# A change to a kernel

A Trainium2 kernel in Tile. Each change is traced through the code before it is run; then its result is given, and at the end why.

## The inputs

From the reference program:

~~~python
kernel_name = 'mk_seq_preln_d1_jaxref_r4_86b858'
def setup_inputs(seed: int=0):
    np.random.seed(seed)
    _w = jnp.asarray
    def _L0_attn_setup():
        import math
        import jax, jax.numpy as jnp
        import numpy as np
        N_EMBD = 256
        N_HEAD = 16
        HEAD_DIM = N_EMBD // N_HEAD
        def alibi_slopes(n_heads):
            start = 2.0 ** (-2.0 ** (-(math.log2(n_heads) - 3)))
            return np.array([start * start ** i for i in range(n_heads)], dtype=np.float32)
        key = jax.random.key(seed)
        k1, k2, k3 = jax.random.split(key, 3)
        B, T, C = (2, 512, N_EMBD)
        x = jax.random.normal(k1, (B, T, C), dtype=jnp.float32)
        w_attn = jax.random.normal(k2, (3 * C, C), dtype=jnp.float32) * (1.0 / math.sqrt(C))
        w_proj = jax.random.normal(k3, (C, C), dtype=jnp.float32) * (1.0 / math.sqrt(C))
        return {'x': x, 'w_attn': w_attn, 'w_proj': w_proj}
    _L0_attn_in = _L0_attn_setup()
    def _L0_ffn_setup():
        import jax, jax.numpy as jnp
        import numpy as np
        H = 16
        E = 8
        EPS = 1e-05
        def _layernorm(x, g, b):
            mu = jnp.mean(x, axis=-1, keepdims=True)
            var = jnp.mean(jnp.square(x - mu), axis=-1, keepdims=True)
            return (x - mu) * jax.lax.rsqrt(var + EPS) * g + b
        key = jax.random.key(seed)
        T, B, C = (256, 8, 256)
        ks = jax.random.split(key, 12)
        s = 0.02
        return {'x': jax.random.normal(ks[0], (T, B, C), jnp.float32), 'in_proj_w': jax.random.normal(ks[1], (3 * C, C), jnp.float32) * s, 'in_proj_b': jnp.zeros((3 * C,), jnp.float32), 'out_w': jax.random.normal(ks[2], (C, C), jnp.float32) * s, 'out_b': jnp.zeros((C,), jnp.float32), 'ln1_g': jnp.ones((C,), jnp.float32), 'ln1_b': jnp.zeros((C,), jnp.float32), 'router_w': jax.random.normal(ks[3], (E, C), jnp.float32) * s, 'router_b': jnp.zeros((E,), jnp.float32), 'w1': jax.random.normal(ks[4], (E, C, C), jnp.float32) * s, 'b1': jnp.zeros((E, C), jnp.float32), 'w2': jax.random.normal(ks[5], (E, C, C), jnp.float32) * s, 'b2': jnp.zeros((E, C), jnp.float32), 'ln2_g': jnp.ones((C,), jnp.float32), 'ln2_b': jnp.zeros((C,), jnp.float32)}
    _L0_ffn_in = _L0_ffn_setup()
    _d = {'L0_attn_x': _L0_attn_in['x'], 'L0_attn_w_attn': _L0_attn_in['w_attn'], 'L0_attn_w_proj': _L0_attn_in['w_proj'], 'L0_ffn_in_proj_w': _L0_ffn_in['in_proj_w'], 'L0_ffn_in_proj_b': _L0_ffn_in['in_proj_b'], 'L0_ffn_out_w': _L0_ffn_in['out_w'], 'L0_ffn_out_b': _L0_ffn_in['out_b'], 'L0_ffn_ln1_g': _L0_ffn_in['ln1_g'], 'L0_ffn_ln1_b': _L0_ffn_in['ln1_b'], 'L0_ffn_router_w': _L0_ffn_in['router_w'], 'L0_ffn_router_b': _L0_ffn_in['router_b'], 'L0_ffn_w1': _L0_ffn_in['w1'], 'L0_ffn_b1': _L0_ffn_in['b1'], 'L0_ffn_w2': _L0_ffn_in['w2'], 'L0_ffn_b2': _L0_ffn_in['b2'], 'L0_ffn_ln2_g': _L0_ffn_in['ln2_g'], 'L0_ffn_ln2_b': _L0_ffn_in['ln2_b']}
    _x0 = _d['L0_attn_x']
    _d['L0_attn_x'] = jax.random.normal(jax.random.fold_in(jax.random.key(seed), 1), (4, 1024, 256), dtype=_x0.dtype)
    del _x0
    return _d
~~~

## The kernel

This version passes the check below. Parts that the changes do not touch are left out, as marked.

~~~python
import math
from contextlib import ExitStack
import concourse.bass as bass
import concourse.tile as tile
from concourse import mybir
from concourse._compat import with_exitstack
F32 = mybir.dt.float32
BF16 = mybir.dt.bfloat16
I32 = mybir.dt.int32
AF = mybir.ActivationFunctionType
ALU = mybir.AluOpType
AX = mybir.AxisListType
PSUM = bass.MemoryType.PSUM
P = 128
B, T, C = 4, 1024, 256
H, D, E = 16, 16, 8
S = 32
G = H // 4
NT = T // P
CC = C // P
QC = 512
EPS = 1e-5
W = 256
PC = W // P
NC = T // W
VD = D + 1
VS = (H - 1) * VD + S + 1
FIRST = (0, 1, 2, 3, 4, 5)
N_COLUMNS = NT * B
N_FIRST = -(-(len(FIRST) * B * P - (E - 1) * (P - 1)) // P)
N_TILES = N_COLUMNS + E - 2
NOWHERE = 1 << 20
STEEP = -400.0
MASKED = -1e30
LEAST, MOST = 1e-15, 1e15
X_BUFS = 10
N_PROBS = 7
TURNED = 2
EARLY = 0
N_OWN = 4
# ... lines 41 to 47 stand in the diff
EXP_ZERO = -126 * math.log(2.0)
IDENT, MASK_Q, MASK_K, K_ROWS, SLOPES, Q_ROW, IOTA, EARLIER = (
    0, P, 2 * P, 3 * P, 3 * P + T, 3 * P + T + G, 3 * P + T + G + 1, 3 * P + T + G + 1 + E,
)
N_CONST = EARLIER + E * E
B_IN, B_OUT, G1, B1, G2, B2, RB = 0, 3 * C, 4 * C, 5 * C, 6 * C, 7 * C, 8 * C
N_ROWS = 8 * C + E
@with_exitstack
def general_layer(ctx: ExitStack, tc: tile.TileContext, x, wq, wk, wv, wp, w_in, w_out, w_r,
               w1, b1, w2, b2, rows, consts, pick, out):
    nc = tc.nc
    pool = lambda name, bufs, **k: tc.tile_pool(name=name, bufs=bufs, **k)
    keep = ctx.enter_context(pool("keep", 1))
    small = ctx.enter_context(pool("small", 4))
    con = keep.tile([P, N_CONST], F32, tag="con", name="con")
    xs = [keep.tile([P, NT, C], F32, tag=f"x{b}", name=f"x{b}") for b in range(B)]
    x_in = lambda b: x[b].rearrange("(n p) c -> p n c", p=P)
    half = NT // 2
    nc.sync.dma_start(xs[0][:, :half], x_in(0)[:, :half])
    nc.scalar.dma_start(con, consts)
    nc.sync.dma_start(xs[0][:, half:], x_in(0)[:, half:])
    first = ExitStack()
    pad = first.enter_context(pool("pad", 1))
    def load(name, src, shape, engine=nc.sync, into=keep):
        t = into.tile(shape, F32, tag=name, name=name)
        engine.dma_start(t, src)
        return t
    wq_sb = load("wq", wq, [P, CC, G * P], nc.scalar, pad)
    wk_sb = load("wk", wk, [P, CC, G * P], nc.scalar, pad)
    wv_sb = load("wv", wv, [P, CC, C], nc.scalar, pad)
    for b in range(1, B):
        nc.sync.dma_start(xs[b], x_in(b))
    wp_sb = load("wp", wp, [P, CC, C], into=pad)
    w_in_sb = load("w_in", w_in, [P, CC, 3 * C])
    w_out_sb = load("w_out", w_out, [P, CC, C])
    w_r_sb = load("w_r", w_r, [P, CC, E])
    b1_sb = load("b1", b1, [P, E * CC])
    b2_sb = load("b2", b2, [E, C])
    pick_sb = load("pick", pick, [E, E * P])
    row_sb = load("rows", rows.partition_broadcast(P), [P, N_ROWS])
    ident = con[:, IDENT:IDENT + P]
    bf = keep.tile([P, 3 * P], BF16, tag="bf", name="bf")
    nc.vector.tensor_copy(bf, con[:, IDENT:IDENT + 3 * P])
    ident_bf, mask_q, mask_k = (bf[:, i * P:(i + 1) * P] for i in range(3))
    k_rows = con[:, K_ROWS:K_ROWS + T]
    pick_bf = keep.tile([E, E * P], BF16, tag="pick_bf", name="pick_bf")
    nc.vector.tensor_copy(pick_bf, pick_sb)
    eps = keep.tile([P, 1], F32, tag="eps", name="eps")
    nc.gpsimd.memset(eps, EPS)
    def row(at, n=C):
        return row_sb[:, at:at + n]
    def normalised(dst, src, n, name):
        stats = small.tile([P, NT, 6], F32, tag="stats", name=f"stats_{name}")
        mv = small.tile([P, NT, 2], F32, tag="mv", name=f"mv_{name}")
        rstd = small.tile([P, NT], F32, tag="rstd", name=f"rstd_{name}")
        for i in range(n):
            nc.vector.bn_stats(stats[:, i], src(i))
            nc.vector.bn_aggr(mv[:, i], stats[:, i])
        nc.scalar.activation(rstd[:, :n], mv[:, :n, 1], AF.Sqrt, bias=eps)
        nc.vector.reciprocal(rstd[:, :n], rstd[:, :n])
        for i in range(n):
            nc.vector.tensor_scalar(
                dst(i), src(i), mv[:, i, 0:1], rstd[:, i:i + 1], ALU.subtract, ALU.mult
            )
    def flipped(dst, src, psum, tag, name, copy):
        for cc in range(CC):
            pt = psum.tile([P, QC], F32, tag=tag, name=f"{name}_{cc}")
            for i in range(4):
                nc.tensor.transpose(
                    pt[:, i * P:(i + 1) * P], src[:, i, cc * P:(cc + 1) * P], ident
                )
            copy(dst[:, cc], pt)
    with first as part:
# ... lines 121 to 127 left out
        for n in range(2):
# ... lines 129 to 131 left out
            values.append(v)
            m = pad.tile([P, NT, P], F32, tag=f"low{n}", name=f"low{n}")
            nc.gpsimd.memset(m, 0.0)
            lowest.append(m)
        turned, ready = {}, {}
# ... lines 137 to 163 left out
        def largest(b, g):
# ... lines 165 to 168 left out
            for hf in range(T // QC):
                at = slice(hf * QC, (hf + 1) * QC)
                for w, t in ((wq_sb, qt), (wk_sb, kt)):
# ... lines 172 to 177 left out
                    if t is qt:
# ... lines 179 to 190 left out
            for i in range(NT):
                for c in range(i // half + 1):
                    own = c == i // half
                    width = (i % half + 1) * P if own else QC
                    for pair in range(2):
                        ps = ps_s.tile([P, 2, QC], F32, tag="s", name=f"sq_{name}")
                        for j in range(2):
                            r = slice((2 * pair + j) * S, (2 * pair + j + 1) * S)
                            nc.tensor.matmul(
                                ps[:, j, :width], qt[r, i * P:(i + 1) * P],
                                kt[r, c * QC:c * QC + width], start=True, stop=not own,
                            )
                        for j in range(2 if own else 0):
                            nc.tensor.matmul(
                                ps[:, j, width - P:width], ident_bf, mask_q,
                                start=False, stop=True,
                            )
                        nc.vector.tensor_reduce(
                            part_low[:, c, i, 2 * pair:2 * pair + 2], ps[:, :, :width],
# ... lines 210 to 226 left out
            ready[b, g] = qt, kt
        def attend(b, g, ys):
            qt, kt = ready.pop((b, g))
            vt = values[b % 2]
            name = f"{b}_{g}"
            for c in range(T // QC):
# ... lines 233 to 241 left out
                waiting = []
                for kb in range(n_k):
                    own = kb >= half * c
                    off = (kb - half * c) * P if own else 0
                    for pair in range(2):
                        ps = ps_s.tile([P, 2, QC], F32, tag="s", name=f"sk_{name}")
                        for j in range(2):
                            r = slice((2 * pair + j) * S, (2 * pair + j + 1) * S)
                            nc.tensor.matmul(
                                ps[:, j, off:], kt[r, kb * P:(kb + 1) * P],
                                qt[r, c * QC + off:(c + 1) * QC], start=True, stop=not own,
                            )
                        for j in range(2 if own else 0):
                            nc.tensor.matmul(
                                ps[:, j, off:off + P], ident_bf, mask_k, start=False, stop=True
                            )
                        pt = probs.tile([P, 2, QC], F32, tag="p", name=f"p_{name}")
                        nc.scalar.activation(pt[:, :, off:], ps[:, :, off:], AF.Exp)
                        waiting.append((kb, off, pair, pt))
                        if len(waiting) > 2:
                            weigh(*waiting.pop(0))
                    yield
                for w in waiting:
# ... lines 265 to 301 left out
        def steps(gen, n):
            for _ in range(n):
                if next(gen, gen) is gen:
# ... lines 305 to 317 left out
    with ExitStack() as part:
# ... lines 319 to 330 left out
        def wide(a):
            return a.unsqueeze(1).to_broadcast([P, B] + list(a.shape)[1:])
        state = [dict() for _ in range(NT)]
        def front(i):
# ... lines 335 to 339 left out
            nc.gpsimd.tensor_tensor(u, u, wide(row(B_OUT)), ALU.add)
# ... lines 341 to 352 left out
            for t in range(B):
                pr = act.tile([P, B, C], F32, tag="pr", name=f"pr_{i}_{t}")
                nc.gpsimd.tensor_tensor(pr, wide(qkv[:, t, 0:C]), qkv[:, :, C:2 * C], ALU.mult)
# ... lines 356 to 393 left out
            nc.gpsimd.tensor_tensor(h, h, wide(row(G1)), ALU.mult)
            nc.gpsimd.tensor_tensor(h, h, wide(row(B1)), ALU.add)
# ... lines 396 to 408 left out
            nc.vector.tensor_tensor(
                key, pm[:, :B * E].rearrange("p (t e) -> p t e", e=E), wide(row(RB, E)), ALU.add
# ... lines 411 to 414 left out
            before = act.tile([P, B, E, E], F32, tag="before", name=f"before_{i}", bufs=1)
# ... lines 416 to 421 left out
            nc.vector.tensor_tensor(
                flat(equal), flat(equal), wide(con[:, EARLIER:EARLIER + E * E]), ALU.mult
# ... lines 424 to 427 left out
            iota = wide(con[:, IOTA:IOTA + E])
# ... lines 429 to 444 left out
        def experts(i):
# ... lines 446 to 448 left out
            for e in range(E):
# ... lines 450 to 465 left out
                st["he"].append(he)
# ... lines 467 to 483 left out
            nc.gpsimd.tensor_tensor(o, o, wide(row(G2)), ALU.mult)
            nc.gpsimd.tensor_tensor(o, o, wide(row(B2)), ALU.add)
# ... lines 486 to 491 left out
        for _ in front(0):
            pass
        for i in range(NT):
            nxt = front(i + 1) if i + 1 < NT else iter(())
            for n, _ in enumerate(experts(i)):
                if n % 3 == 0:
                    next(nxt, None)
# ... lines 499 to 501 left out
def fast_layer(ctx: ExitStack, tc: tile.TileContext, odd, x, wq, wk, wv, wp, w_in, w_out, w_r,
# ... lines 503 to 506 left out
    small = ctx.enter_context(pool("small", 4))
# ... lines 508 to 525 left out
    def bank(name):
        return ps_m.tile([P, QC], F32, tag="m", name=name)
# ... lines 528 to 563 left out
    for k, at in enumerate((G1, B1, B_OUT, B_IN + 2 * C)):
        nc.sync.dma_start(columns[:, k], rows[at:at + C].rearrange("(c p) -> p c", p=P))
    row_sb = load("rows", rows[G1:].partition_broadcast(P), [P, N_ROWS - G1])
    def row(at, n=C):
        return row_sb[:, at - G1:at - G1 + n]
    def wide(a):
        return a.unsqueeze(1).to_broadcast([P, B] + list(a.shape)[1:])
# ... lines 571 to 602 left out
    slots = [const(f"slots{g}", [P, W + T], into=pad) for g in range(G)]
    def key_rows(g, lo, hi, engine):
# ... lines 605 to 607 left out
        if g == 0:
            for i in range(lo // P, hi // P):
                late = slots[g][:, W + i * P + P // 2:W + (i + 1) * P]
                engine.tensor_scalar(late, late, at_block[:, i:i + 1], None, ALU.add)
# ... lines 612 to 626 left out
        stats, mv, _ = tiles
# ... lines 628 to 630 left out
        _, mv, rstd = tiles
# ... lines 632 to 634 left out
        tiles = norm_tiles(name, tag)
# ... lines 636 to 659 left out
    y_of, r_of = (
        [
            dram.tile(shape + [size * P], F32, tag=f"{name}_{u}", name=f"{name}_{u}")
            for u, (n, i, size) in enumerate(units)
# ... lines 664 to 667 left out
    sums, at = [], 0
    for n, i, size in units:
        sums.append(all_sums[:, at:at + size * H])
        at += size * H
    wqk = const("wqk", [P, 2, CC, C], into=pad)
    held = {}
# ... lines 674 to 684 left out
    def turn(n):
        xn = held.pop(("xn", n))
        xt = act.tile([P, CC, W], F32, tag="xt", name=f"xt_{n}", bufs=2)
        pm = bank(f"xtp_{n}")
# ... lines 689 to 696 left out
    def project_qk(n, half):
        c, b = batches[n]
        xt = held["xt", n]
        pm = bank(f"qkp_{n}_{half}")
# ... lines 701 to 716 left out
    def value(n):
        c, b = batches[n]
        xt, vt = held.pop(("xt", n)), values[b % 2]
        pm = bank(f"vp_{n}")
# ... lines 721 to 733 left out
        n, i, _ = units[u]
# ... lines 735 to 739 left out
        n, i, _ = units[u]
# ... lines 741 to 755 left out
        some = QC // (size * P)
# ... lines 757 to 763 left out
    def score(u, g, r):
# ... lines 765 to 769 left out
        ps = [ps_s.tile([P, 2, QC], F32, tag="s", name=f"sk_{name}_{k}") for k in range(2)]
        width = 0
        for kb, off in blocks_of(u, r):
            to = width + size * P - off
            for h in range(4):
                rows_ = slice(h * S, (h + 1) * S)
                nc.tensor.matmul(
                    ps[h // 2][:, h % 2, width:to],
# ... lines 778 to 781 left out
        for pair in range(2):
            pt = probs.tile([P, 2, QC], F32, tag="p", name=f"p_{name}_{pair}")
            nc.scalar.activation(
                pt[:, :, :width], ps[pair][:, :, :width], AF.Exp, scale=1.0 / math.sqrt(D)
            )
            pts.append(pt)
# ... lines 788 to 797 left out
    def weigh(u, g, r, pts):
# ... lines 799 to 805 left out
        elif r == 0 and last:
            held["pv"] = bank(f"pv_{u}_{g}").rearrange("p (g w) -> p g w", w=W)
        pv = held["pv"][:, g % 2, :size * P]
        at_p = 0
        for k, (kb, off) in enumerate(blocks_of(u, r)):
# ... lines 811 to 852 left out
        some = P // D
# ... lines 854 to 865 left out
        at = xs[batches[n]][:, i:i + size].rearrange("p n c -> p (n c)")
        nc.vector.tensor_tensor(at, at, pm[:, :size * C], ALU.add)
    def project(u):
        yc, _ = held.pop(("y", u))
        pm = bank(f"op_{u}")
# ... lines 871 to 880 left out
        at = slice(j * S, (j + 1) * S)
        nc.gpsimd.tensor_copy(slot_sum[at, at], at_row[at].to_broadcast([S, S]))
    def load_slotted():
        held["wp"] = []
        for pair in range(G // 2):
# ... lines 886 to 892 left out
            held["wp"].append(w)
    def normalise(g):
# ... lines 895 to 897 left out
        pm = bank(f"sum_{g}")[:, :P]
        nc.tensor.matmul(pm, slot_sum, yt, start=True, stop=True)
        nc.vector.reciprocal(yn, pm)
        nc.vector.tensor_tensor(yn, yn, yt, ALU.mult)
    def project_slots():
        pm = bank(f"op_{last_unit}")
# ... lines 904 to 909 left out
    def numbered(name, shape, pattern, up=0, base=0, dtype=F32, into=keep):
        n = const(name + "_i", shape, I32, into)
        nc.gpsimd.iota(n, pattern=pattern, base=base, channel_multiplier=up)
        if dtype is I32:
# ... lines 914 to 918 left out
    ones_bf = const("ones_bf", [P, P], BF16)
# ... lines 920 to 926 left out
    def prepare():
        nc.vector.tensor_scalar(lower, mask, -1.0, None, ALU.is_lt)
        nc.vector.memset(ones_bf, 1.0)
# ... lines 930 to 934 left out
    class Routing:
        def __init__(self):
            self.placed = 0
        def prepare(self):
# ... lines 939 to 947 left out
            self.by_128, self.left, self.tile_of, self.late = (
                const(name, [P, N_COLUMNS]) for name in ("by_128", "left", "tile_of", "late")
# ... lines 950 to 978 left out
        def count_first(self):
            pm = bank("counts")
            nc.tensor.matmul(pm[:, :E], ones_bf, self.so_far, start=True, stop=True)
# ... lines 982 to 992 left out
        def count_all(self, hot):
            self.all = bank("counts_all")[:, :E]
            for k, of_one in enumerate([self.so_far] + [hot[:, t] for t in range(B)]):
                nc.tensor.matmul(self.all, ones_bf, of_one, start=k == 0, stop=k == B)
# ... lines 997 to 1013 left out
        def tabulate_first(self):
# ... lines 1015 to 1022 left out
            tile_of, late_, by = (a[:, :n] for a in (self.tile_of, self.late, self.by_128))
# ... lines 1024 to 1037 left out
        def prepare_rest(self, stage):
            n = len(FIRST) * B
            if stage == 0:
                tile_of, late_ = self.tile_of[:, :n], self.late[:, :n]
# ... lines 1042 to 1049 left out
            else:
# ... lines 1051 to 1053 left out
                self.spread(late["at_place"][:, :B], n, n + B)
        def tabulate_rest(self):
# ... lines 1056 to 1062 left out
            rest = const("rest", [P, E])
            nc.vector.tensor_tensor(rest, tiles, self.tiles, ALU.subtract)
            until = const("until1", [P, E])
            nc.vector.tensor_tensor_scan(until, one_e, rest, 0.0, ALU.mult, ALU.add)
# ... lines 1067 to 1089 left out
        def tabulate(self, n, first, end, tile_of, whose):
# ... lines 1091 to 1118 left out
            if n == 0:
                who = table("who_f", [P, 3, n_tiles])
                yield "D", 1.2
                pm = bank("who_first")[:, :3 * n_tiles].rearrange("p (a n) -> p a n", n=n_tiles)
# ... lines 1123 to 1128 left out
            else:
                at_place, n_first = late["at_place"], len(FIRST) * B
                self.spread(at_place[:, B:], N_COLUMNS - B, N_COLUMNS)
                pm = bank("who")[:, :3 * n_tiles].rearrange("p (a n) -> p a n", n=n_tiles)
# ... lines 1133 to 1172 left out
            tables.append(t)
# ... lines 1174 to 1179 left out
    def prepare_biases(stage):
        if stage == 0:
# ... lines 1182 to 1186 left out
            b2_rows = fact.tile([E, C], F32, tag="before", name="b2_rows")
            nc.scalar.dma_start(b2_rows, b2)
            b_row = fact.tile([1, 2 * C], F32, tag="u", name="b_row", bufs=2)
            for k, at in enumerate((B_IN, B_OUT)):
# ... lines 1191 to 1199 left out
        if three is out_bf:
            nc.vector.tensor_tensor(src, src, router["passed"][0:1, :C], ALU.add)
        n, width = src.shape
        rest = fact.tile([n, width], F32, tag="pr", name="rest", bufs=2)
        nc.vector.tensor_copy(rest, src)
        pieces = fact.tile([n, 3, width], BF16, tag="turned", name="pieces", bufs=TURNED)
        for k in range(3):
            nc.vector.tensor_copy(pieces[:, k], rest)
            nc.sync.dma_start(three[k * n:(k + 1) * n, :width], pieces[:, k])
            if k < 2:
                nc.vector.tensor_tensor(rest, rest, pieces[:, k], ALU.subtract)
    router = {}
    def prepare_router(stage):
        gain, shift, b_out, b_v = (columns[:, k].unsqueeze(2) for k in range(4))
        if stage == 0:
# ... lines 1215 to 1220 left out
            pm = bank("turned_w")
# ... lines 1222 to 1236 left out
        if stage == 2:
            pm = bank("passed")
# ... lines 1239 to 1251 left out
        pm = bank("router")
# ... lines 1253 to 1258 left out
        for k, w in enumerate((weigh_, weigh_, w_r_sb)):
# ... lines 1260 to 1272 left out
        router.update(total=told[:, 0], b_out=told[:, 1], rest=told[:, 2])
    def front(i, fact, more, last):
# ... lines 1275 to 1279 left out
        yield "R", 1.2
# ... lines 1281 to 1288 left out
        def flipped(src, name):
# ... lines 1290 to 1292 left out
            for cc in range(CC):
                pt = bank(f"{name}p_{i}_{cc}")
# ... lines 1295 to 1311 left out
        def projected_qkv(t, lo, hi):
            pq = bank(f"qkvp_{i}_{t}")[:, :hi - lo]
            for cc in range(CC):
# ... lines 1315 to 1318 left out
                if not lo + cc:
                    nc.tensor.matmul(pq[:, :C], ones_bf, in_bf, start=False, stop=False)
# ... lines 1321 to 1330 left out
        def routed():
            nc.vector.tensor_tensor(
                u_[:, :, C:], qkv[:, :, 3 * C:], wide(router["b_out"]), ALU.add
# ... lines 1334 to 1338 left out
        for t in range(B):
# ... lines 1340 to 1343 left out
            nc.vector.tensor_tensor(pr, wide(qkv[:, t, 0:C]), qkv[:, :, C:2 * C], ALU.mult)
# ... lines 1345 to 1371 left out
        if last:
# ... lines 1373 to 1375 left out
            def turned_sum(t, pr):
                pt = bank(f"ctp_{i}_{t}")[:, :C].rearrange("p (c q) -> p c q", q=P)
# ... lines 1378 to 1409 left out
        for t in range(B):
            pm = bank(f"ao_{i}_{t}")[:, :C + E]
# ... lines 1412 to 1416 left out
            nc.tensor.matmul(pm, ones_bf, out_bf, start=False, stop=True)
# ... lines 1418 to 1431 left out
        yield "R", 1.2
# ... lines 1433 to 1440 left out
        nc.vector.tensor_tensor(key, each_e(mv[:, :, 0]), wide(router["total"]), ALU.mult)
        nc.vector.tensor_tensor(key, taken, key, ALU.subtract)
        nc.vector.tensor_tensor(key, key, each_e(rstd), ALU.mult)
        nc.vector.tensor_tensor(key, key, wide(router["rest"]), ALU.add)
# ... lines 1445 to 1448 left out
        before = fact.tile([P, B, E, E], F32, tag="before", name=f"before_{i}")
        equal = fact.tile([P, B, E, E], F32, tag="equal", name=f"equal_{i}")
        their = key.unsqueeze(2).to_broadcast([P, B, E, E])
# ... lines 1452 to 1456 left out
        nc.vector.tensor_tensor(
            flat(equal), flat(equal), wide(con(EARLIER, E * E)), ALU.mult
# ... lines 1459 to 1462 left out
        iota = wide(con(IOTA, E))
# ... lines 1464 to 1470 left out
        nc.vector.tensor_tensor(u, u, wide(row(G1)), ALU.mult)
        nc.vector.tensor_tensor(u, u, wide(row(B1)), ALU.add)
# ... lines 1473 to 1476 left out
        pm = bank(f"place_{i}")
        place = pm[:, :B * E].rearrange("p (t e) -> p t e", e=E)
        nc.tensor.matmul(place, lower, hot, start=True, stop=False)
        for t in range(B - 1):
            nc.tensor.matmul(
                place[:, t + 1:], ones_bf, hot[:, t:t + 1].to_broadcast([P, B - 1 - t, E]),
                start=False, stop=False,
            )
        nc.tensor.matmul(
            place, ones_bf, part.so_far.unsqueeze(1).to_broadcast([P, B, E]),
# ... lines 1487 to 1498 left out
            part.spread_first(0, len(FIRST) // 2 * B)
        if part.placed == len(FIRST):
            part.spread_first(len(FIRST) // 2 * B, len(FIRST) * B)
            running.insert(0, Running(part.tabulate_first()))
    late = {}
    class Tile:
        def __init__(self, table, j):
            self.table, self.j, self.name = table, j, f"{table.n}_{j}"
            self.w1 = self.w2 = None
        def gather(self, hx):
            t = self.table
            self.hx = hx
            nc.gpsimd.indirect_dma_start(
                out=self.hx, out_offset=None, in_=t.rows_of,
                in_offset=bass.IndirectOffsetOnAxis(ap=t.rows_[:, self.j:self.j + 1], axis=0),
                bounds_check=t.n_rows - 1, oob_is_err=False,
            )
        def load_weights(self):
            at = nc.values_load(
                self.table.at_w[0:1, self.j:self.j + 1], engines=[mybir.EngineType.SP],
                min_val=0, max_val=(E - 2) * CC * C,
                skip_runtime_bounds_check_because="an expert is 1 to E - 1",
            )
            self.w1, self.w2 = (
                const(f"{name}_{self.name}", [P, CC, C], into=late["tail"])
                for name in ("w1", "w2")
            )
            for t, src in ((self.w1, w1), (self.w2, w2)):
                nc.sync.dma_start(
                    t.rearrange("p c f -> p (c f)"),
                    src.rearrange("p e c f -> p (e c f)")[:, bass.ds(at + CC * C, CC * C)],
                )
        def copy_w1(self):
            at = nc.values_load(
                self.table.at_w[0:1, self.j:self.j + 1], engines=[mybir.EngineType.Activation],
                min_val=0, max_val=(E - 2) * CC * C,
                skip_runtime_bounds_check_because="an expert is 1 to E - 1",
            )
            self.w1 = late["work"].tile(
                [P, CC, C], F32, tag="w1", name=f"w1_{self.name}", bufs=N_W1
            )
            nc.scalar.copy(
                self.w1.rearrange("p c f -> p (c f)"), late["w1"][:, bass.ds(at, CC * C)]
            )
        def stages(self):
            work, ps, j, name = late["work"], late["ps"], self.j, self.name
            pt = ps.tile([P, CC, P], F32, tag="t", name=f"mtp_{name}")
            for cc in range(CC):
                nc.tensor.transpose(pt[:, cc], self.hx[:, cc * P:(cc + 1) * P], ident)
            mt = work.tile([P, CC, P], F32, tag="mt", name=f"mt_{name}")
            nc.scalar.copy(mt, pt)
            if not self.w1:
                self.copy_w1()
            yield
            if not self.w2:
                at = nc.values_load(
                    self.table.at_w[0:1, j:j + 1], engines=[mybir.EngineType.PE],
                    min_val=0, max_val=(E - 2) * CC * C,
                    skip_runtime_bounds_check_because="an expert is 1 to E - 1",
                )
            sel = self.table.chosen[:, j:j + 1].to_broadcast([P, P])
            ph = ps.tile([P, CC, P], F32, tag="h", name=f"hid_{name}")
            for fc in range(CC):
                for cc in range(CC):
                    nc.tensor.matmul(
                        ph[:, fc], self.w1[:, cc, fc * P:(fc + 1) * P], mt[:, cc],
                        start=cc == 0, stop=False,
                    )
                nc.tensor.matmul(
                    ph[:, fc], b_bf[0][:, fc * P:(fc + 1) * P], sel, start=False, stop=True
                )
            late["n_hid"] += 1
            ge = work.tile([P, CC, P], F32, tag="ge", name=f"ge_{name}")
# ... lines 1572 to 1578 stand in the diff
            self.v = late["oe"][:, late["n_oe"] % 2]
            late["n_oe"] += 1
            for fc in range(CC):
                nc.tensor.matmul(
                    self.v, ge[:, fc],
                    self.w2[:, fc] if self.w2 else late["w2"][:, bass.ds(at + fc * C, C)],
                    start=fc == 0, stop=False,
                )
            if self.by_product:
                nc.tensor.matmul(self.v, ident, self.hx[:, :C], start=False, stop=False)
# ... lines 1589 to 1604 stand in the diff
            nc.vector.scalar_tensor_tensor(
                o, t.v, mv[:, k, 0:1], row(G2), ALU.subtract, ALU.mult
            )
            nc.vector.scalar_tensor_tensor(
# ... lines 1609 to 1616 stand in the diff
                out=out.rearrange("t n c -> (t n) c"),
                out_offset=bass.IndirectOffsetOnAxis(ap=t.table.out_rows[:, t.j:t.j + 1], axis=0),
                in_=o, in_offset=None, bounds_check=B * T - 1, oob_is_err=False,
            )
            if late["n_out"]:
# ... lines 1622 to 1631 stand in the diff
            if tiles_to_do and self.n_fetched - self.n_finished < len(given):
                t = tiles_to_do.pop(0)
                t.by_product = t.table.n == 0 or len(tiles_to_do) < 2
                t.gather(given[self.n_fetched % len(given)])
                if self.n_fetched < N_OWN:
# ... lines 1637 to 1661 stand in the diff
                last = [(t, t.stages())]
            if self.fetched and self.n_fetched > 2 * N_OWN + 1:
                t, _ = self.fetched[0]
                if not t.w1:
# ... lines 1666 to 1675 stand in the diff
            self.stages, self.slot, self.was, self.ready = stages, -9, None, 0.0
            self.next()
        def next(self):
            self.kind = next(self.stages, "end")
            if self.kind != "end":
                self.kind, self.cost, *self.more = self.kind
    queue, running = [], []
    slot = [0]
    to_load, left_x = [], [0] * NC
    def load_next():
        while to_load and (
            to_load[0] < X_BUFS or left_x[(to_load[0] - X_BUFS) // B] == PC
        ):
            load_x(to_load.pop(0))
    def start_fronts():
        while queue and len(running) < 2:
            running.append(Running(queue.pop(0)))
    def take_E(cost=0.0, most=E_SLOT):
        slot[0] += 1
        start_fronts()
        for it in list(running) if most > 0 else ():
            if it.kind in ("E", "N", "R", "P") and it.slot < slot[0] - (it.kind == "P"):
                of_it = it.cost if it.kind in ("E", "P") else 0.0
                if cost and cost + of_it > most:
                    continue
                cost += of_it
                it.slot, it.was = slot[0], "E"
                it.next()
                if it.kind == "end":
                    running.remove(it)
        return cost
    def take_D(cost):
        slot[0] += 1
        for it in list(running):
            while it.kind[0] in "Dd":
                if it.kind == "DQ" and ("qkv",) in held:
                    break
                if it.kind != "d" or it.slot < slot[0]:
                    if it.slot >= slot[0] - (it.was == "E"):
                        break
                if cost and cost + it.cost > D_SLOT:
                    break
                if it.kind == "DQ":
                    held["qkv",] = True
                cost += it.cost
                it.slot, it.was = slot[0], "D"
                it.next()
            if it.kind == "end":
                running.remove(it)
        return cost
    begins = [0]
    for u in range(len(units)):
        begins.append(begins[-1] + G * n_rounds(u) // 2)
    of_E, of_D = {}, {}
    def at_E(k, what):
        of_E.setdefault(k, []).append(what)
    def at_D(k, cost, what):
        of_D.setdefault(k, []).append((cost, what))
    def slots_of(n, half):
        return lambda: [fill_slots(n, 2 * half + k) for k in range(2)]
    for u, (n, i, size) in enumerate(units):
        c, b = batches[n]
        q = begins[u - 1] if u else -2
        e = begins[u + 1]
        if u == n:
            if n > 2:
                at_E(2 * begins[n - 3], lambda n=n: to_load.append(n))
            for k in range(3):
                at_E(2 * q - 7 + k, lambda n=n, k=k: x_norm(n, k))
            at_D(q - 2, 0.9, lambda n=n: turn(n))
            at_D(q - (n == 0), 1.7, lambda n=n: project_qk(n, 0))
            at_D(q + (n > 0), 1.7, lambda n=n: project_qk(n, 1))
            at_D(q + 2, 1.7, lambda n=n: value(n))
# ... lines 1749 to 1770 left out
    def compact_weights():
        for k, copy in enumerate((nc.scalar.copy, nc.gpsimd.tensor_copy)):
# ... lines 1773 to 1781 left out
        at_E(-8, lambda g=g: key_rows(g, 0, W, nc.vector if g else nc.gpsimd))
        at_E(1 + g, lambda g=g: key_rows(g, W, T, nc.vector if g else nc.gpsimd))
    at_E(-5, lambda: [fill_slots(0, g) for g in range(2)])
    at_E(-3, lambda: [fill_slots(0, g) for g in range(2, G)])
    at_E(4, prepare)
    at_E(6, part.prepare)
    for k, at in enumerate((-6, 12, 13, 14, 23)):
        at_E(at, lambda k=k: prepare_biases(k))
    at_D(9, 1.0, lambda: prepare_router(0))
    at_D(10, 1.5, lambda: prepare_router(1))
    at_D(11, 1.2, lambda: prepare_router(2))
    fetching = [True]
    def E_slot(k, most=E_SLOT):
        for what in of_E.pop(k, ()):
            what()
        load_next()
        if tables and fetching:
            experts.fetch()
        return take_E(0.0, most)
    def D_slot(p):
        todo = of_D.pop(p, ())
        for _, what in todo:
            what()
        return take_D(sum(cost for cost, _ in todo))
    for p in range(-6, 0):
        E_slot(2 * p)
        D_slot(p)
        E_slot(2 * p + 1)
    rounds = [
        (u, g, r) for u in range(len(units)) for g in range(G) for r in range(n_rounds(u))
    ]
    waiting, to_fill = [], []
    def score_next(k):
        u, g, r = rounds[k]
        waiting.append((u, g, r, score(u, g, r)))
        if r == n_rounds(u) - 1 and u < last_unit:
            to_fill.append((u + 1, g))
    def fill():
        while to_fill:
            fill_slots(*to_fill.pop(0))
    for p in range(len(rounds) // 2):
        most = E_SLOT if p < begins[(NC - 1) * B] else E_LATE
        then = most if p < len(rounds) // 2 - 1 else 0.0
        score_next(2 * p)
        E_slot(2 * p, most)
        D_slot(p)
        fill()
        take_E(0.0, then)
        score_next(2 * p + 1)
        while len(waiting) > 2:
            weigh(*waiting.pop(0))
        fill()
        E_slot(2 * p + 1, then)
    for it in waiting:
        weigh(*it)
    attention.close()
    for p in range(len(rounds) // 2, len(rounds) // 2 + 3):
        for k in (2 * p, 2 * p + 1):
            for what in of_E.pop(k, ()):
                what()
            if k % 2 == 0:
                for _, what in of_D.pop(p, ()):
                    what()
    assert not of_E and not of_D, (sorted(of_E), sorted(of_D))
    for g in range(2, G):
        normalise(g)
    load_sums(last_unit)
    project_slots()
    tail = ctx.enter_context(pool("tail", 1))
    work = ctx.enter_context(pool("work", 2))
    ps_x = ctx.enter_context(pool("ps_x", 1, space=PSUM))
    w1_sb, w2_sb = (const(name, [P, E - 1, CC, C], into=tail) for name in ("w1", "w2"))
    def load_layer(sb, src):
# ... lines 1855 to 1861 stand in the diff
        if k < EARLY + X_BUFS - B - G // 2:
            given.append(xpool.tile([P, 2 * C], F32, tag="x", name=f"given{k}"))
        else:
            given.append(const(f"given{k}", [P, 2 * C], into=tail))
    for _ in range(N_OWN):
        experts.fetch()
    fetching.clear()
    load_layer(w1_sb, w1)
    running += [Running(it) for it in queue]
    queue.clear()
    good = ends.tile([P, B * NT * H], F32, tag="yc", name="good", bufs=2)
    n_good = small.tile([P, 1], F32, tag="n_good", name="n_good")
    n_bad = small.tile([P, 1], BF16, tag="n_bad", name="n_bad")
    def check_sums():
        nc.vector.tensor_scalar(good, all_sums, LEAST, None, ALU.is_ge)
        nc.vector.scalar_tensor_tensor(good, all_sums, MOST, good, ALU.is_le, ALU.mult)
        nc.vector.tensor_reduce(n_good, good, AX.X, ALU.add)
        nc.vector.tensor_scalar(
            n_bad, n_good, -1.0, float(B * NT * H), ALU.mult, ALU.add
        )
    of_late = [(LOAD_W2, lambda: load_layer(w2_sb, w2))]
    late["at_place"] = ends.tile([P, 2 * B, P], BF16, tag="su", name="at_places", bufs=2)
    def prepare_rest():
        yield "E", 1.0
        part.prepare_rest(0)
        yield "EC", 2.2
        part.prepare_rest(1)
    threads = [Running(front(NT - 1, fact, 1, True))] + running + [Running(prepare_rest())]
# ... lines 1890 to 1895 stand in the diff
        return max(it.ready, free[engine_of[it.kind[0]]])
    def take(it, at):
        on, kind, end = engine_of[it.kind[0]], it.kind, at + it.cost
        if kind == "DQ":
            held["qkv",] = True
        free[on] = end
        for cost in it.more:
            free["PE"] = max(free["PE"], at) + cost
        it.next()
        it.ready = end + LAG
# ... lines 1906 to 1927 stand in the diff
            tile_step()
# ... lines 1929 to 1951 stand in the diff
    flag = ctx.enter_context(tc.tile_pool(name="flag", bufs=1))
    odd = flag.tile([P, 1], I32, tag="odd", name="odd")
    fast_layer(tc, odd, *args)
    again = nc.values_load(
        odd[0:1, 0:1], min_val=0, max_val=1,
        skip_runtime_bounds_check_because="a comparison's result",
    )
    with tc.If(again > 0):
        general_layer(tc, *args)
def _constants():
    import numpy as np
    start = 2.0 ** (-2.0 ** (-(math.log2(H) - 3)))
    slopes = np.array([start * start ** i for i in range(H)], dtype=np.float32)
    p = np.arange(P)
    con = np.zeros((P, N_CONST), np.float32)
    con[:, IDENT:IDENT + P] = np.eye(P)
    later = p[None, :] > p[:, None]
    con[:, MASK_Q:MASK_Q + P] = np.where(later, MASKED, 0.0)
    con[:, MASK_K:MASK_K + P] = np.where(later.T, MASKED, 0.0)
    con[:, K_ROWS:K_ROWS + T] = np.arange(T) - T // 2
    con[p % S == D + 1, K_ROWS:K_ROWS + T] = 1.0
    for h in range(H):
        con[h % 4 * S + D, SLOPES + h // 4] = slopes[h]
    con[p % S == D + 1, SLOPES:SLOPES + G] = 1.0
    con[p % S == D, Q_ROW] = 1.0
    con[:, IOTA:IOTA + E] = 1 + np.arange(E)
    con[:, EARLIER:EARLIER + E * E] = np.tril(np.ones((E, E)), -1).ravel()
    pick = np.repeat(np.eye(E, dtype=np.float32), P, axis=1)
    return con, pick
def kernel(**inputs):
    import numpy as np
    import concourse.bacc as bacc
    from concourse.bass_utils import run_bass_kernel_spmd
    a = {k: np.asarray(v) for k, v in inputs.items()}
    def turned(w):
        return w.T.reshape(CC, P, -1).transpose(1, 0, 2)
    def slotted(w):
        wide = np.zeros((H, S, C), w.dtype)
        wide[:, :D] = w.reshape(H, D, C)
        return turned(wide.reshape(H * S, C))
    w_attn = a["L0_attn_w_attn"]
    con, pick = _constants()
    arrays = {
        "x": a["L0_attn_x"],
        "wq": slotted(w_attn[:C]),
        "wk": slotted(w_attn[C:2 * C]),
        "wv": turned(w_attn[2 * C:]),
        "wp": turned(a["L0_attn_w_proj"]),
        "w_in": turned(a["L0_ffn_in_proj_w"]),
        "w_out": turned(a["L0_ffn_out_w"]),
        "w_r": turned(a["L0_ffn_router_w"]),
        "w1": np.stack([turned(w) for w in a["L0_ffn_w1"]], 1),
        "b1": a["L0_ffn_b1"].reshape(E * CC, P).T,
        "w2": np.stack([turned(w) for w in a["L0_ffn_w2"]], 1),
        "b2": a["L0_ffn_b2"],
        "rows": np.concatenate([
            a["L0_ffn_" + k]
            for k in ("in_proj_b", "out_b", "ln1_g", "ln1_b", "ln2_g", "ln2_b", "router_b")
        ]),
        "consts": con,
        "pick": pick,
    }
    arrays = {f"in_{k}_dram": np.ascontiguousarray(v) for k, v in arrays.items()}
    nc = bacc.Bacc("TRN2", target_bir_lowering=False, num_devices=1)
    args = [
        nc.dram_tensor(k, v.shape, mybir.dt.from_np(v.dtype), kind="ExternalInput").ap()
        for k, v in arrays.items()
    ]
    args.append(nc.dram_tensor("out_0_dram", (B, T, C), F32, kind="ExternalOutput").ap())
    with tile.TileContext(nc) as tc:
        tile_layer(tc, *args)
    r = run_bass_kernel_spmd(nc, [arrays], core_ids=[0])
    return r.results[0]["out_0_dram"]
~~~

## The check

Each version is built for the chip and then run in the instruction-level simulator with its race detector on. The run must end, and the outputs must be finite and agree with the reference within bounds. A version can fail by a data race, a semaphore race, a deadlock, NaN or inf, wrong values, a read of memory that it has not written, or a refusal by the build. The simulator fills memory that was never written with NaN and refuses most reads of bytes that still belong to an earlier tile. Tile gives a tile its slot at its first write; tiles of one tag take their slots in the order in which the code first writes them, while other ready work may be reordered; a deadlock over slots is found when the kernel is built.

## Change 1, to the kernel above

~~~diff
--- before.py
+++ after.py
@@ -41,7 +41,8 @@
 N_GIVEN = 18
 N_W1 = 3
 HELD_BACK = 5
-TILE = (("PE", 2.6), ("DVE", 1.7), ("ACT", 1.9), ("POOL", 2.3))
+TILE = (("PE", 2.6), ("ACT", 1.9), ("POOL", 1.1))
+NOT_YET, WHO, TABLE, GATHER = 0.5, 7.5, 10.0, 1.1
 TILE_HALF, LAG, COPIED, FIRST_BY, W1_THERE, LOAD_W2 = 1.3, 0.2, 1.0, 0.1, 22.0, 10.0
 KQ_BUFS = 2
 D_SLOT, E_SLOT, E_LATE = 5.6, 2.5, 3.6
@@ -1572,7 +1573,8 @@
             nc.scalar.activation(ge, ph, AF.Gelu)
             yield
             if late["n_oe"] % 2 == 0:
-                if late["wide"] and late["n_oe"] % 4:
+                late["n_wide"] += late["wide"]
+                if late["n_wide"] % 6 in (1, 2, 3):
                     late["oe"] = bank(f"oe_{name}").rearrange("p (k c) -> p k c", c=C)
                 else:
                     late["oe"] = ps.tile([P, 2, C], F32, tag="o", name=f"oe_{name}", bufs=3)
@@ -1589,16 +1591,18 @@
             nc.tensor.matmul(self.v, sel, b_bf[1], start=False, stop=True)
     def finish_tiles(two):
         n, name = len(two), two[0].name
+        by_product = two[0].by_product and two[-1].by_product
+        yield "E", n * (0.7 if by_product else 1.1)
         for t in two:
             if not t.by_product:
                 own = t.hx[:, :C]
                 nc.vector.tensor_tensor(own, own, t.v, ALU.add)
                 t.v = own
+                experts.n_released += 1
         mv, rstd = norm_stats(lambda k: two[k].v, n, f"v_{name}", "_v")
+        yield "R", 0.75
         norm_root(rstd, n)
-        yield
-        if experts.waiting():
-            yield
+        yield "E", n * 1.0
         os = []
         for k, t in enumerate(two):
             o = late["work"].tile([P, C], F32, tag="o", name=f"o_{t.name}", bufs=4)
@@ -1609,8 +1613,8 @@
                 o, o, rstd[:, k:k + 1], t.hx[:, C:2 * C], ALU.mult, ALU.add
             )
             os.append(o)
-        if experts.waiting():
-            yield
+            experts.n_released += t.by_product
+        yield "R", n * 1.2
         for t, o in zip(two, os):
             nc.gpsimd.memset(spare, 0.0)
             ins = nc.gpsimd.indirect_dma_start(
@@ -1622,10 +1626,11 @@
                 tc.declare_no_dep(ins.ins, group="rows", reason="a token is in one tile")
             tc.add_to_no_dep_group("rows", ins.ins)
             late["n_out"] += 1
+        experts.n_finished += n
     class Experts:
         def __init__(self):
             self.step, self.fetched = 0, []
-            self.n_fetched = self.n_finished = 0
+            self.n_fetched = self.n_finished = self.n_released = 0
             self.under_way, self.done, self.finishing = [], [], []
         def fetch(self):
             self.step += 1
@@ -1637,25 +1642,19 @@
                     t.load_weights()
                 self.n_fetched += 1
                 self.fetched.append((t, self.step))
-        def finish(self):
-            for it in list(self.finishing):
-                n, stages = it
-                if next(stages, self) is self:
-                    self.finishing.remove(it)
-                    self.n_finished += n
-            n = 1 if self.done and len(self.done) + len(self.under_way) + self.waiting() < 3 else 2
-            if len(self.done) >= n:
-                two, self.done = self.done[:n], self.done[n:]
-                self.finishing.append((len(two), finish_tiles(two)))
-                next(self.finishing[-1][1])
+        def make_room(self):
+            if late["n_oe"] % 2 == 0:
+                while late["n_oe"] - self.n_released >= (12 if late["wide"] else 6):
+                    it = self.finishing[0]
+                    take(it, begin(it))
         def waiting(self):
             return len(tiles_to_do) + len(self.fetched)
+        def to_step(self):
+            return self.waiting() + len(self.under_way)
         def left(self):
             return (len(tiles_to_do) + len(self.fetched)
                     + len(self.under_way) + len(self.done) + len(self.finishing))
-        def advance(self, finish=True):
-            if finish:
-                self.finish()
+        def advance(self):
             last = []
             if self.fetched and self.fetched[0][1] <= self.step - 3:
                 t, _ = self.fetched.pop(0)
@@ -1666,10 +1665,17 @@
                     t.copy_w1()
             for it in last + self.under_way[::-1]:
                 t, stages = it
+                self.make_room()
                 if next(stages, self) is self:
                     self.under_way.remove(it)
                     self.done.append(t)
             self.under_way += last
+            rest = len(self.done) + len(self.under_way) + self.waiting()
+            n = 1 if rest < 3 else 2
+            while len(self.done) >= n:
+                two, self.done = self.done[:n], self.done[n:]
+                self.finishing.append(Running(finish_tiles(two)))
+                self.finishing[-1].ready = free["PE"] + LAG
     experts = Experts()
     class Running:
         def __init__(self, stages):
@@ -1855,7 +1861,7 @@
         for lo, hi in ((1, 3), (3, 5), (5, E)):
             nc.sync.dma_start(sb[:, lo - 1:hi - 1], src[:, lo:hi])
     late.update(
-        tail=tail, work=work, ps=ps_x, wide=False, n_oe=0, n_out=0, n_hid=0,
+        tail=tail, work=work, ps=ps_x, wide=False, n_wide=0, n_oe=0, n_out=0, n_hid=0,
         w1=w1_sb.rearrange("p e c f -> p (e c f)"), w2=w2_sb.rearrange("p e c f -> p (e c f)"),
     )
     for k in range(EARLY, N_GIVEN):
@@ -1890,6 +1896,8 @@
     free = {"PE": 8.0, "DVE": 6.0, "ACT": 2.0, "POOL": 6.0}
     threads[0].ready = 9.0
     engine_of = {"E": "DVE", "P": "DVE", "A": "ACT", "N": "ACT", "R": "POOL", "D": "PE", "d": "PE"}
+    never = Running(iter([("E", 0.0)]))
+    never.ready = 1e8
     def begin(it):
         if it.kind == "DQ" and ("qkv",) in held or it.kind[1:] == "C" and part.placed < NT - 1:
             return 1e9
@@ -1906,22 +1914,26 @@
         if on == "PE" and it.kind != "d":
             it.ready = end + COPIED
         if it.kind == "end":
-            threads.remove(it)
+            (threads if it in threads else experts.finishing).remove(it)
     def tile_begin():
         return max(free["PE"], W1_THERE if experts.n_fetched > 2 * N_OWN else 0.0)
-    def tile_step(finish=True):
+    def tile_step():
         at = tile_begin()
         for on, cost in TILE:
-            if on != "DVE" or experts.finishing or len(experts.done) == 2:
-                free[on] = max(free[on], at) + cost
+            free[on] = max(free[on], at) + cost
         experts.fetch()
-        experts.advance(finish)
+        experts.advance()
+    def next_of(its):
+        return min((begin(it) + wait, n, it) for n, (it, wait) in enumerate(its))
     while threads:
         for at, what in list(of_late):
             if free["PE"] >= at:
                 of_late.remove((at, what))
                 what()
-        at, _, it = min((begin(it) + FIRST_BY * n, n, it) for n, it in enumerate(threads))
+        at, _, it = next_of(
+            [(it, FIRST_BY * n) for n, it in enumerate(threads)]
+            + [(it, NOT_YET) for it in experts.finishing[:2]]
+        )
         if (
             tile_begin() + TILE_HALF < at and experts.waiting() > HELD_BACK
         ):
@@ -1929,23 +1941,30 @@
         else:
             take(it, begin(it))
     for _ in range(HELD_BACK // 2):
-        tile_step(False)
+        tile_step()
+    free["PE"] = max(free["PE"], free["DVE"] + WHO)
+    free["DVE"] += TABLE
+    free["POOL"] = max(free["POOL"], free["DVE"])
     for _ in part.tabulate_rest():
         pass
-    late["n_oe"] += late["n_oe"] % 2
     late["wide"] = True
     for _ in range(2):
+        free["POOL"] += GATHER
         experts.fetch()
     n = 0
     while experts.left():
-        tile_step()
-        n += 1
-        if n == 8:
-            check_sums()
-        if n == 11:
-            pm = bank("n_badp")
-            nc.tensor.matmul(pm[:, :1], ones_bf, n_bad, start=True, stop=True)
-            nc.vector.tensor_scalar(odd, pm[:, :1], 0.0, None, ALU.not_equal)
+        at, _, it = next_of([(it, 0.0) for it in experts.finishing[:2]] or [(never, 0.0)])
+        if at > tile_begin() and experts.to_step():
+            tile_step()
+            n += 1
+            if n == 12:
+                check_sums()
+            if n == 15:
+                pm = ps_x.tile([P, CC, P], F32, tag="t", name="n_badp")[:, 0]
+                nc.tensor.matmul(pm[:, :1], ones_bf, n_bad, start=True, stop=True)
+                nc.vector.tensor_scalar(odd, pm[:, :1], 0.0, None, ALU.not_equal)
+        else:
+            take(it, begin(it))
 @with_exitstack
 def tile_layer(ctx: ExitStack, tc: tile.TileContext, *args):
     nc = tc.nc
~~~

### Trace

1. The hunks, in order.
 - Constants: `TILE` loses DVE, and `NOT_YET`, `WHO`, `TABLE` and `GATHER` are added. These are planning numbers.
 - `stages`: the choice between PSUM tag "m" and tag "o" now goes by `n_wide % 6`.
 - `finish_tiles`: yields costs and counts `n_released`; `n_finished` moves to its end.
 - `Experts`: `finish` becomes `make_room`, `to_step` is added, and pairing moves to the end of `advance`.
 - `late.update` gains `n_wide`; `never` is added.
 - `take` now also removes from `experts.finishing`, `tile_step` loses its `finish` argument, and the main loop now also chooses among `experts.finishing`.
 - Tail: the rounding of `n_oe` is removed, `n_badp` moves from "m" to ps_x tag "t", and the triggers move to n == 12 and n == 15.

2. Names. `make_room` uses `take` and `begin`, and `advance` uses `free` and `Running`. All are bound later in the enclosing function. `advance` is printed only inside `tile_step`, which runs after them; the earlier `E_slot` calls only `fetch`. `n_wide=0` is set before any stage runs. `late["n_wide"] += late["wide"]` adds a bool, which is legal. This closes.

3. The generator protocol. `Running.next` reads `self.kind, self.cost, *self.more`. Each yield in `finish_tiles` is a pair, and kinds "E" and "R" map to DVE and POOL. At exhaustion the kind is "end", and `(threads if it in threads else experts.finishing).remove(it)` takes it out of the right list. For `never`, `begin` gives 1e8. Is it ever taken? With `finishing` empty and `to_step()` at 0, any done tile would remain in `left()`. But `rest < 3` sets n = 1 and the `while` empties `done`, so the loop ends instead. With `to_step()` positive, `tile_begin()` is far below 1e8. It is never taken.

4. Does `finishing[0]` exist in `make_room`? One tile ends its stages per advance, since each under-way tile moves one yield. On entry `done` holds at most one tile. `n_oe - n_released >= 6` therefore needs unreleased tiles in `finishing`, and each `take` moves the head on towards release. The while loop ends.

5. Could the counter `n_finished` let a gather overwrite a `given` slot early? It counts tiles rather than naming them, so a later pair finishing first would break it: slot `n_fetched % 18` would be gathered before the earlier pair's reads are emitted. Take heads A and B. A's first `ready` is no later than B's. If A takes stage k first, its end on that engine is no later than B's, so its next `ready` is no later either; a tie falls to the smaller n. Both carry the same wait, and `make_room` takes only the head. B cannot pass A at any stage, so pairs finish in order. The slot is safe.

6. SBUF tiles inside finishing. Only `finishing[:2]` may move, so two pairs are open at once. Tag "o" with `bufs=4` holds two pairs of outputs; a third pair starts after the first has ended. The statistics of at most two pairs live across yields; their exact buffer count is in left-out lines.

7. PSUM while not wide. `n_wide` is 0, so every tile is "o" with three buffers, two values each: the limit of 6. Table 0's tiles all have `by_product` true and are released after the third-stage reads, in order. The seventh value starts only after the oldest pair's reads are emitted. This closes.

8. PSUM when wide. `n_wide` = 1, 2, 3 gives "m", 4, 5, 6 gives "o", 7 gives "m" again. Any six consecutive tiles, the last three narrow ones included, hold at most three of each tag. Limit 12 is six tiles. ps_x takes t, h and three o, five banks of the eight the Trainium skill's PSUM page gives, leaving room for three "m". The bufs line of ps_m is left out; three is consistent with the limit. "who" is an "m" tile used before the switch, inside `tabulate_rest`, which is drained before wide is set.

9. Removed rounding. `n_oe` may be odd at the switch, for example 13. Then the next tile writes half 1 of the narrow tile already held, and only even counts allocate. The first half is a finished accumulation group; a later start clears written bits, not data, by the skill's PSUM page. No harm.

10. Release order across the tables. A `by_product` pair releases in its second E, but a pair of table 1 releases in its first E. Pair A = tiles 16 and 17 (N_FIRST is 18) is the last true pair; B = 18 and 19 releases early. Could the count read 10 while A is still unread and its bank comes up again six tiles later? That needs pairs 8 to 13 all waiting, tile 28 about to start, and A not through its third stage. At the switch the narrow limit leaves about two pairs plus one tile waiting. DVE and POOL then stand at DVE+10 and DVE+12.2, against PE at least at DVE+7.5, about three steps' delay. Afterwards POOL spends 2·1.1 + 0.75 + 2.4 = 5.35 per pair against 5.2 on PE, so the backlog stays near four or five pairs. B can move only when A is at the head, and A's second E follows one short R. Six waiting pairs are not reached on these numbers, though the margin is thin.

11. The final two tiles are true again, but no further six tiles follow them. Early false releases are in order among themselves.

12. `n_badp`: the matmul writes `[:, 0][:, :1]` of a "t" tile with one buffer. The previous "t" is read by `nc.scalar.copy(mt, pt)`, emitted in the same `tile_step`; the next transpose comes after `odd` is read out. `n_bad` is written at n == 12, before n == 15. Remaining steps: about 3 waiting, up to 20 from table 1, plus two to drain, about 25. So n reaches 15 and `odd` is written before `values_load`.

13. Progress when `given` is full: `tile_step` still raises `free["PE"]` by 2.6, so the head's begin is reached, and a finished pair frees slots. There is no endless build loop.

14. Weighing. The riskiest access is the reuse of the output banks under a release count that runs out of order at tiles 16 to 19. `while late["n_oe"] - self.n_released >= (12 if late["wide"] else 6)` together with the two-pair window of `finishing[:2]` holds it. A miss there, or fewer "m" buffers than three, could show as a deadlock at build. No certain fault appears; the forecast is that the version passes.

Verdict before the run: it passes the check (chance of passing: 78 in 100).

### Result

The version passed the check.

## Why change 1 passed

A near version deadlocked:

~~~text
DeadlockException: Deadlock detected!
Tile mv_v_0_14_9118 (needed by I-9121, InstBNStatsAggregate from kernel.py::630) is waiting for a slot of tag 'mv_v' of pool 'small' (bufs=4); all of that tag's slots are held by mv_v_0_10_9038, mv_v_0_12_9046, mv_v_0_6_8966, mv_v_0_8_9003.
Tile oe_1_0_9191 (needed by I-9192, InstMatmult from kernel.py::1584) is waiting for a slot of tag 'o' of pool 'ps_x' (bufs=3); all of that tag's slots are held by oe_0_10_8803, oe_0_6_8633, oe_0_8_8721.
If the tiles on a line above must be live at the same time, raise bufs= for their tag or give some of them another tag.
  line 2040, in kernel: with tile.TileContext(nc) as tc:
~~~

From that version to this one:

~~~diff
--- before.py
+++ after.py
@@ -1933,5 +1933,5 @@
         at, _, it = next_of(
             [(it, FIRST_BY * n) for n, it in enumerate(threads)]
-            + [(it, NOT_YET) for it in experts.finishing]
+            + [(it, NOT_YET) for it in experts.finishing[:2]]
         )
         if (
@@ -1954,5 +1954,5 @@
     n = 0
     while experts.left():
-        at, _, it = next_of([(it, 0.0) for it in experts.finishing] or [(never, 0.0)])
+        at, _, it = next_of([(it, 0.0) for it in experts.finishing[:2]] or [(never, 0.0)])
         if at > tile_begin() and experts.to_step():
             tile_step()
~~~

The easiest place to break is the number of finishing pairs open at once. Each pair takes its statistics tiles from `small` in its first stage, through `norm_stats`, and reads them until its second "E". A `by_product` pair also keeps its output bank until that second "E"; any other pair copies its values out in its first stage.

The passing version offers only `experts.finishing[:2]` to `next_of`, and `make_room` takes only `finishing[0]`. So at most two pairs are between stages, and a third starts only after one has ended.

The near version offered the whole list. Its message shows four `mv_v` slots held by pairs 0_6, 0_8, 0_10 and 0_12, with `mv_v_0_14` waiting at `bufs=4`. So a fifth pair's statistics were emitted while none of the four holders had given up its slot. Tag "o" shows the other side: `oe_1_0` waits while `oe_0_6`, `oe_0_8` and `oe_0_10` hold all three slots, and those are outputs of the same unfinished pairs. Likely the later pair's statistics stood ahead of the older pairs' closing "E" in the DVE's order, so neither line could move.

The rule comes from the message and the code: no more tiles of a tag may be live than `bufs`, when what frees a slot is issued behind what waits for one.

On a chip. No chip run of this version is shown, and a pass in the simulator leaves that open.

The trace in hindsight. Step 6 decided it: two pairs open at once. The order argued in step 5 holds for the near version too, so it does not tell the two apart. Step 6 left the statistics' buffer count to left-out lines, yet `small = ctx.enter_context(pool("small", 4))` is printed; the message gives `mv_v` four buffers.

Step 4 holds: the oldest tile comes last in `last + self.under_way[::-1]`, so when a tile ends, the pairing at the end of `advance` runs before the next `make_room`.

Steps 8 and 10 rested on estimates: the "m" buffer count is left out, and the backlog was judged from planning numbers. The pass settles for this build that neither deadlocks. Step 12's step count was an estimate too; the result shows `odd` was written.

To carry over. When a Tile change splits work into stages that a planner interleaves, count how many instances can be between first write and last read at once, and compare that with the `bufs` of every tag they hold.
